# A change to a kernel

A Trainium2 kernel in raw Bass. Each change is traced through the code before it is run; then its result is given, and at the end why.

## The inputs

From the reference program:

~~~python
kernel_name = 'mk_xattn_ffn_d1_seqx_r8_d5d75f'
~~~

The reference program's inputs, by name, type and shape:

~~~text
x: float32 [8, 56, 128]
ctx_1024: float32 [8, 1500, 128]
L0_xattn_Wq: float32 [128, 1024]
L0_xattn_Wk: float32 [128, 1024]
L0_xattn_Wv: float32 [128, 1024]
L0_xattn_Wo: float32 [1024, 128]
L0_ffn_phi_w: float32 [2048, 128]
L0_ffn_phi_b: float32 [2048]
L0_ffn_expert_w: float32 [64, 128, 128]
L0_ffn_expert_b: float32 [64, 128]
~~~

## The kernel

This version passes the check below. Parts that the changes do not touch are left out, as marked.

~~~python
from contextlib import ExitStack
import concourse.bass as bass
from concourse import mybir
F32 = mybir.dt.float32
F32R = mybir.dt.float32r
ALU = mybir.AluOpType
ACT = mybir.ActivationFunctionType
AX = mybir.AxisListType
def xattn_softmoe_kernel(
    nc: bass.Bass,
    x: bass.AP,
    ctx_1024: bass.AP,
    Wq: bass.AP,
    Wk: bass.AP,
    Wv: bass.AP,
    Wo: bass.AP,
    phi_w: bass.AP,
    phi_b: bass.AP,
    expert_w: bass.AP,
    expert_b: bass.AP,
    out: bass.AP,
):
    B, T, D = x.shape
    M = ctx_1024.shape[1]
    INNER = Wq.shape[1]
    DH = 64
    HEADS = INNER // DH
    ROWS = HEADS * T
    NT = ROWS // 128
    NC = 12
    CK = M // NC
    KB = 3
    KW = M // KB
    CPB = NC // KB
    PAIRS = B // 2
    PT = 2 * T
    TOK = B * T
    EPS = 1e-5
    SCALE = DH ** -0.5
    N_EXP, _, H = expert_w.shape
    SLOTS = phi_w.shape[0]
    P_SLOT = SLOTS // N_EXP
    NS = SLOTS // 128
    EPT = 128 // P_SLOT
    NQ = TOK // PT
    LC = SLOTS // 512
    BW = 256
    BR = SLOTS // BW
    assert ROWS == NT * 128 and NT == 7 and M == NC * CK and KW <= 512 and D == 128
    GROUPS = ((0, 2), (2, 5), (5, 7))
    NG = len(GROUPS)
    NP = 5
    PLACES = ((0, 1, 2, 3, 4, 0, 1), (3, 4, 0, 1, 2, 3, 4))
    def wait(eng, sem, value):
        if isinstance(value, int) and value <= 0:
            return
        eng.wait_ge(sem, value)
    with ExitStack() as ctx:
        def sem(name):
            return ctx.enter_context(nc.semaphore(name))
        def sb(name, shape, dt=F32):
            return ctx.enter_context(nc.sbuf_tensor(name, shape, dt))
        scores = ctx.enter_context(nc.psum_tensor("scores", [128, KB, 512], F32))
        turned = ctx.enter_context(nc.psum_tensor("turned", [128, 2, 512], F32))
        acc = ctx.enter_context(nc.psum_tensor("acc", [128, 512], F32))
        misc = ctx.enter_context(nc.psum_tensor("misc", [128, 2, 512], F32))
# ... lines 67 to 80 left out
        def at(name, shape, dt, address):
            return nc.alloc_sbuf_tensor_at(name, shape, dt, offset=address)
        def nbytes(shape):
            n = 4
            for d in shape[1:]:
                n *= d
            return n
        def take(name, shape, dt=F32):
            address = place[0]
            place[0] += (nbytes(shape) + 31) // 32 * 32
            return at(name, shape, dt, address), address
        pT_h, pT_h_at = take("pT_h", [128, NP, NC, 128], F32R)
        pT_l, pT_l_at = take("pT_l", [128, NP, NC, 128], F32R)
        TILE = nbytes([1, NC, 128])
# ... lines 95 to 109 left out
        qk_raw, qk_raw_at = take("qk_raw", [D, HEADS, T])
        logit1, logit1_at = take("logit1", [PT, SLOTS])
        ctx_raw, raw_at = take("ctx_raw", [CK, NC, D])
        ctx_nh, ctx_nl, ctx_th, ctx_tl = [ctx_nh0, ctx_nh1], [ctx_nl0, ctx_nl1], [ctx_th0, ctx_th1], [ctx_tl0, ctx_tl1]
        qk_h, qk_l = [qk_h0, qk_h1], [qk_l0, qk_l1]
        wvo, _ = take("wvo", [D, HEADS, D])
# ... lines 116 to 122 left out
        rden_row = nc.dram_tensor("rden_row", [NG, 128, 3], F32, kind="Internal").ap()
# ... lines 124 to 131 left out
        wk_sb = at("wk_sb", [D, INNER], F32, pT_h_at + KB4)
# ... lines 133 to 136 left out
        wo_sb = at("wo_sb", [128, HEADS // 2, D], F32, pT_h_at + 3 * TILE + KB4)
        wvT = at("wvT", [128, HEADS // 2, D], F32, pT_h_at + 3 * TILE + 2 * KB4)
        AHEAD = (6, 7, 2, 3, 4, 5)
        QKB = nbytes([1, HEADS, T])
        NA = T * len(AHEAD)
# ... lines 142 to 173 left out
        wk_in = sem("wk_in")
# ... lines 175 to 181 left out
        xn_ready = sem("xn_ready")
        xnT_pe = sem("xnT_pe")
        xnT_dve = sem("xnT_dve")
        setup_pe = sem("setup_pe")
        setup_act = sem("setup_act")
        setup_dve = sem("setup_dve")
        ctx0_in = [sem(f"ctx0_in{k}") for k in range(KB)]
        ctx_in = sem("ctx_in")
        ctx_nat = sem("ctx_nat")
        nat_hi = sem("nat_hi")
        ctxT_pe = sem("ctxT_pe")
        ctxT_hi = sem("ctxT_hi")
        ctxT_lo = sem("ctxT_lo")
        qk_pe = sem("qk_pe")
        qk_hi = sem("qk_hi")
        qk_lo = sem("qk_lo")
        wqk_hi = sem("wqk_hi")
        wqk_lo = sem("wqk_lo")
        xa_hi = sem("xa_hi")
        xa_lo = sem("xa_lo")
        ahead_pe = sem("ahead_pe")
        ahead_act = sem("ahead_act")
        qkb_hi = sem("qkb_hi")
# ... lines 205 to 280 left out
        S0, S1, S2, T0, T1, ACC, M0, M1 = range(8)
        def bank(k):
            return [scores[:, 0, :], scores[:, 1, :], scores[:, 2, :], turned[:, 0, :],
                    turned[:, 1, :], acc[:, :], misc[:, 0, :], misc[:, 1, :]][k]
        RING = (T0, T1, S1, S2)
        LOGIT_BANKS = ((M0, M0, M1, M0), (M0, M0, M1, M0), (M0, M1, M0, M1), RING)
        SLOT_BANKS = (S0, ACC, M1, M0)
        def blocks4(ap, w=128):
            return ap[:, 0:4 * w].rearrange("p (h c) -> p h c", h=4)
        def rounds_of_qk(t):
            return min(4, -(-(-(-128 * (t + 1) // T)) // 4))
        LAST = PAIRS - 1
        HALF = SLOTS // 2
        QUARTER = SLOTS // 4
        EPB = N_EXP // LC
        PARTS = ((0, LAST), (LAST, NQ))
        ROW_PARTS = ((0, 112), (112, CK))
        block = ctx.enter_context(nc.Block())
        @block.sync
        def _(sp):
            sp.dma_start(x_sb[:, :, :], x_v).then_inc(x_in, 16)
            sp.dma_start(wk_sb[:, :], Wk).then_inc(wk_in, 16)
            def load_ctx(b):
                sp.wait_ge(ctxT_pe, KB * b)
                sp.wait_ge(ctx_nat, b)
                sp.dma_start(ctx_raw[:, :, :], ctx_v[b]).then_inc(ctx_in, 16)
            def spread_rden(n, a, grp):
                t0, t1 = GROUPS[grp]
                w = t1 - t0
                row = rden_row[grp].rearrange("r t -> (r t)")[0:128 * w]
                sp.wait_ge(rden_dve, n)
                sp.dma_start(row.rearrange("(r t) -> r t", t=w), rden[:, a * NT + t0:a * NT + t1]).then_inc(rden_out, 16)
                sp.wait_ge(rden_out, 16 * n)
                wait(sp, oT_dve, n - 1)
                sp.dma_start(rbc[:, 0:128 * w], row.partition_broadcast(128)).then_inc(rbc_in, 16)
            load_ctx(1)
            sp.wait_ge(bias_zero, 1)
            for p in (0, 32):
                sp.dma_start(b_raw[p:p + BR, :], phi_b.rearrange("(c e) -> c e", c=BR)).then_inc(bias_in, 16)
            for b in range(B):
                if b > 0:
                    spread_rden(NG * b, (b + 1) % 2, 2)
                spread_rden(NG * b + 1, b % 2, 0)
                if b + 2 < B:
                    load_ctx(b + 2)
                spread_rden(NG * b + 2, b % 2, 1)
                if b == 1:
                    sp.wait_ge(ahead_pe, HEADS)
                    sp.dma_start(phi_sb[:, :, :], phi_w.rearrange("(k p) d -> p k d", p=128)).then_inc(phi_in, 16)
            sp.wait_ge(turned_pe, KB * B * NT)
            eb_v = expert_b.rearrange("(k n) h -> n k h", n=EPT)
            for n in range(EPT):
                sp.dma_start(eb[n * P_SLOT:(n + 1) * P_SLOT, :, :],
                             eb_v[n].partition_broadcast(P_SLOT)).then_inc(eb_in, 16)
            sp.wait_ge(pv_pe, NG * B)
            sp.dma_start(ew[:, :, :], expert_w.rearrange("n d h -> d n h")).then_inc(ew_in, 16)
            for part, (q0, q1) in enumerate(PARTS):
                sp.wait_ge(out_dve, part + 1)
                sp.dma_start(out_v[:, q0:q1, :], out_sb[:, q0:q1, :]).then_inc(stored, 16)
            sp.wait_ge(stored, 16 * len(PARTS))
        @block.gpsimd
        def _(pool):
# ... lines 343 to 348 left out
                             fill=1.0, base=0, pattern=[[-1, 128]],
                             channel_multiplier=1).then_inc(ident_ready, 1)
            pool.wait_ge(ident_ready, 1)
            gp.tensor_tensor(pick[:, :], ident[:, 0:BR], ident[:, 32:32 + BR], ALU.add).then_inc(pick_ready, 1)
            def split_ctx(b, a, first=False):
                if first:
                    for k in range(KB):
                        pool.wait_ge(ctx0_in[k], 16 * len(ROW_PARTS))
                else:
                    pool.wait_ge(ctx_in, 16 * b)
                wait(pool, pv_pe, NG * (b - 1))
                gp.tensor_tensor(ctx_nh[a][:, :, :].rearrange("p j d -> p (j d)"),
                                 ctx_raw[:, :, :].rearrange("p j d -> p (j d)"),
                                 zero[0:CK, :].broadcast_to([CK, NC * D]), ALU.add).then_inc(nat_hi, 1)
                pool.wait_ge(nat_hi, b + 1)
                gp.tensor_tensor(ctx_nl[a][:, :, :], ctx_raw[:, :, :],
                                 ctx_nh[a][:, :, :].bitcast(F32), ALU.subtract).then_inc(ctx_nat, 1)
            def split_qk(b):
                a = b % 2
                if b == 1:
                    pool.wait_ge(qk_lo, 4)
                    raw = qk_raw[:, :, :]
                else:
                    pool.wait_ge(ahead_act, HEADS)
                    pool.wait_ge(scores_pe, KB * NT * (b - 1))
                    raw = ahead[:, AHEAD.index(b), :, :]
                gp.tensor_tensor(qk_h[a][:, :, :], raw, zero[:, :].unsqueeze(2).broadcast_to([D, HEADS, T]),
                                 ALU.add).then_inc(qkb_hi, 1)
# ... lines 377 to 379 left out
            def split_weights():
                pool.wait_ge(setup_act, 5)
                pool.wait_ge(setup_dve, 3)
                pool.wait_ge(xnT_dve, 2)
                gp.tensor_tensor(wqk_h[:, :, :], wqk[:, :, :], zero[:, :].unsqueeze(2).broadcast_to([D, HEADS, D]),
# ... lines 385 to 395 left out
            def root(n, q0, q1):
                pool.wait_ge(ln_var, n + 1)
                gp.tensor_tensor(lnrs[:, q0:q1], lnvar[:, q0:q1], neghalf[0:PT, q0:q1],
                                 ALU.pow).then_inc(ln_rs, 1)
            def by_expert(ap):
                return ap[:, :].rearrange("p (n s) -> p n s", n=N_EXP)
            def dispatch_shift(q):
                pool.wait_ge(dmax_dve, 2 * (q + 1))
                if q == 1:
                    pool.wait_ge(qkb_lo, B - 1)
                gp.tensor_tensor(by_expert(disp[q]), by_expert(logit[q]),
                                 dmax[q][:, :].unsqueeze(2).broadcast_to([PT, N_EXP, P_SLOT]),
                                 ALU.subtract).then_inc(dsub_pool, 1)
            def dispatch_scale(q):
                pool.wait_ge(drec_dve, q + 1)
                gp.tensor_tensor(by_expert(disp[q]), by_expert(disp[q]),
                                 dsum[q][:, :].unsqueeze(2).broadcast_to([PT, N_EXP, P_SLOT]),
                                 ALU.mult).then_inc(disp_pool, 1)
            def combine_scale(q, end=SLOTS):
                pool.wait_ge(crec_dve, q + 1)
                part = comb[q][:, 0:end].rearrange("p (n s) -> p n s", s=P_SLOT)
                gp.tensor_tensor(part, part,
                                 csum[q][:, :].unsqueeze(1).broadcast_to([PT, end // P_SLOT, P_SLOT]),
                                 ALU.mult).then_inc(comb_pool, 1)
            def combine_shift(q, n0=0, n1=N_EXP):
                pool.wait_ge(cmax_dve, q + 1)
                if q == LAST:
                    pool.wait_ge(last_dsub, LC)
                gp.tensor_tensor(by_expert(comb[q])[:, n0:n1, :], by_expert(logit[q])[:, n0:n1, :],
                                 cmax[q][:, :].unsqueeze(1).broadcast_to([PT, n1 - n0, P_SLOT]),
                                 ALU.subtract).then_inc(csub_pool, 1)
            def last_scale(c):
                e0, e1 = EPB * c, EPB * c + EPB
                pool.wait_ge(last_drec, c + 1)
                gp.tensor_tensor(by_expert(disp[LAST])[:, e0:e1, :], by_expert(disp[LAST])[:, e0:e1, :],
                                 dsum[LAST][:, e0:e1].unsqueeze(2).broadcast_to([PT, EPB, P_SLOT]),
                                 ALU.mult).then_inc(last_disp, 1)
            def slot_root(r):
                pool.wait_ge(mv_dve, r + 1)
                ks = slice(4 * r, 4 * r + 4)
                gp.tensor_scalar(xt_nb[:, ks], xt_mv[:, ks, 0], -1.0, None, ALU.mult)
                gp.tensor_scalar(xt_var[:, ks], xt_mv[:, ks, 1], EPS, None, ALU.add).then_inc(var_pool, 1)
                pool.wait_ge(var_pool, r + 1)
                gp.tensor_tensor(xt_rs[:, ks], xt_var[:, ks], neghalf[:, 0:4], ALU.pow).then_inc(rs_pool, 1)
                pool.wait_ge(rs_pool, r + 1)
                gp.tensor_tensor(xt_nb[:, ks], xt_nb[:, ks], xt_rs[:, ks], ALU.mult).then_inc(nb_pool, 1)
# ... lines 442 to 496 left out
        def _(pe):
            mm = nc.tensor.matmul
            tr = nc.tensor.transpose
            def turn_ctx(b, k, m, first=False):
                if first:
                    pe.wait_ge(ctx0_in[k], 16 * len(ROW_PARTS))
                else:
                    pe.wait_ge(ctx_in, 16 * b)
                for c in range(CPB):
                    last = tr(misc[:, m, CK * c:CK * c + CK], ctx_raw[:, CPB * k + c, :], ident[0:CK, 0:CK])
                last.then_inc(ctxT_pe, 1)
            def make_qk(r, k):
                for c in range(4):
                    last = mm(bank(k)[:, PT * c:PT * c + PT], wqk[:, 4 * r + c, :],
                              xnT[:, 0:PT], start=True, stop=True)
                last.then_inc(qk_pe, 1)
            def ahead_head(h, m):
                o = misc[:, m, 0:NA]
                mm(o, wqk_h[:, h, :], xa_h[:, :], start=True, stop=False)
                mm(o, wqk_h[:, h, :], xa_l[:, :], start=False, stop=False)
                mm(o, wqk_l[:, h, :], xa_h[:, :], start=False, stop=True).then_inc(ahead_pe, 1)
            def turn_weight(w, half, k):
                for c in range(4):
                    j = 4 * half + c
                    last = tr(bank(k)[:, 128 * c:128 * c + 128], w[:, 128 * j:128 * j + 128], ident[:, :])
                last.then_inc(setup_pe, 1)
            def head_products(wT, right, r, k):
                p = DH * (r % 2)
                for c in range(4):
                    j = r // 2 * 4 + c
                    last = mm(bank(k)[:, 128 * c:128 * c + 128], wT[p:p + DH, j, :],
                              right[p:p + DH, j, :], start=True, stop=True)
                last.then_inc(setup_pe, 1)
            def head_pairs(wT, right, r, k0, k1):
                for c in range(4):
                    j = r // 2 * 4 + c
                    first = mm(bank(k0)[:, 128 * c:128 * c + 128], wT[0:DH, j, :], right[0:DH, j, :],
                               start=True, stop=True)
                    if c == 3:
                        first.then_inc(setup_pe, 1)
                    second = mm(bank(k1)[:, 128 * c:128 * c + 128], wT[DH:128, j, :], right[DH:128, j, :],
                                start=True, stop=True)
                second.then_inc(setup_pe, 1)
            def keep_busy(n):
                for _ in range(n):
                    mm(bank(ACC)[:, :].rearrange("p (c r) -> p c r", c=4), ident[:, :],
                       ident[:, :].unsqueeze(1).broadcast_to([128, 4, 128]), start=True, stop=True)
            def turn_xn(q0, q1):
                for q in range(q0, q1):
                    last = tr(bank(ACC)[:, PT * q:PT * q + PT], xn[:, q, :], ident[0:PT, 0:PT])
                last.then_inc(xnT_pe, 1)
            pe.wait_ge(ident_ready, 1)
            keep_busy(2)
            pe.wait_ge(wq_in, 16)
            turn_weight(wq_sb, 0, S0)
            turn_weight(wq_sb, 1, S1)
            pe.wait_ge(wk_in, 16)
            turn_weight(wk_sb, 0, S2)
            turn_weight(wk_sb, 1, T0)
            pe.wait_ge(xn_ready, 1)
            turn_xn(0, 1)
            turn_ctx(0, 0, 1, first=True)
            pe.wait_ge(setup_act, 3)
            pe.wait_ge(setup_dve, 1)
            head_pairs(wqT, wkT, 0, T1, S0)
            turn_ctx(0, 1, 0, first=True)
            pe.wait_ge(setup_act, 4)
            pe.wait_ge(setup_dve, 2)
            pe.wait_ge(xnT_dve, 1)
            make_qk(0, ACC)
            def make_scores(g, a, t):
                wait(pe, exp_act, g)
                rows = slice(128 * t, 128 * t + 128)
                hi = qk_h[a][:, :, :].rearrange("p h t -> p (h t)")[:, rows]
                lo = qk_l[a][:, :, :].rearrange("p h t -> p (h t)")[:, rows]
                for k in range(KB):
                    o = scores[:, k, 0:KW]
                    keys = slice(KW * k, KW * k + KW)
                    if g == 0:
                        pe.wait_ge(ctxT_lo, k + 1)
                        if k == 0:
                            turn_ctx(0, 2, 1, first=True)
                    mm(o, hi, ctx_th[a][:, keys], start=True, stop=False)
                    mm(o, hi, ctx_tl[a][:, keys], start=False, stop=False)
                    mm(o, lo, ctx_th[a][:, keys], start=False, stop=True).then_inc(scores_pe, 1)
            def turn_probs(g, u, k):
                m = (KB * u + k) % 2
                wait(pe, pT_lo, KB * g + k - 1)
                if k == 0:
                    pe.wait_ge(exp_act, g + 1)
                for c in range(CPB):
                    j = CPB * k + c
                    last = tr(turned[0:CK, m, 128 * c:128 * c + 128], prob[u][:, CK * j:CK * j + CK],
                              ident[:, :])
                last.then_inc(turned_pe, 1)
            def context_product(b, grp, chunks, by_bank=False):
                a = b % 2
                t0, t1 = GROUPS[grp]
# ... lines 595 to 611 left out
            def spread_last_rden():
                t0, t1 = GROUPS[2]
                for t in range(t0, t1):
                    last = tr(misc[:, 0, 128 * (t - t0):128 * (t - t0) + 128],
                              rden[:, NT + t:NT + t + 1].broadcast_to([128, 128]), ident[:, :])
                last.then_inc(rbc_pe, 1)
            def project(r):
                for h in range(8 * r, 8 * r + 8):
                    last = mm(misc[:, 1, 0:PT].rearrange("p (b t) -> p b t", b=2), wvo[:, h, :],
                              oT[:, :, h, :], start=(h == 0), stop=(h == HEADS - 1))
                return last
            def turn_phi(n, k):
                for c in range(4):
                    last = tr(bank(k)[:, 128 * c:128 * c + 128], phi_sb[:, 4 * n + c, :], ident[:, :])
                last.then_inc(phi_pe, 1)
            def turn_y(q, k):
                pe.wait_ge(y_act, q + 1)
                tr(bank(k)[0:PT, 0:D], yT[:, PT * q:PT * q + PT], ident[:, :]).then_inc(yturn_pe, 1)
            def turn_x2n(q, k):
                pe.wait_ge(x2n_dve, q + 1)
                tr(bank(k)[:, 0:PT], x2n[:, q, :], ident[0:PT, 0:PT]).then_inc(x2nT_pe, 1)
            def logits(q, c):
                o = bank(LOGIT_BANKS[q][c])[0:PT, :]
                mm(o, x2nT[:, PT * q:PT * q + PT], phiT[:, 512 * c:512 * c + 512], start=True, stop=False)
                for e in range(512 // BW):
                    row = 512 // BW * c + e
                    last = mm(o[:, BW * e:BW * e + BW], pick[:, row:row + 1].broadcast_to([128, PT]),
                              b_hl[:, :], start=False, stop=(e == 512 // BW - 1))
                last.then_inc(logit_pe, 1)
            def mid_step(b, t):
# ... lines 642 to 650 left out
                if b == 1 and t == 5:
                    pe.wait_ge(ctxT_lo, KB * (b + 2))
                    ahead_head(13, 0)
                if b in (4, 6) and t == 0:
# ... lines 655 to 666 left out
            def end_step(b, t):
# ... lines 668 to 673 left out
                if 1 <= t <= 3 and b < B - 1:
                    if t > 1:
                        pe.wait_ge(ctxT_lo, KB * (b + 1) + t - 1)
                    elif b == 1:
                        pe.wait_ge(ahead_act, 3)
# ... lines 679 to 699 left out
                if b == 2 and t == 5:
                    pe.wait_ge(ctxT_lo, KB * (b + 2))
                    turn_phi(2, M0)
                if b == 2 and t == 6:
                    pe.wait_ge(phi_cp, 3)
                    turn_phi(3, M0)
                if b in (3, 5) and t == 4:
                    pe.wait_ge(ctxT_lo, KB * (b + 2))
                    pe.wait_ge(x2nT_act, i)
                    pe.wait_ge(phi_cp, LC)
# ... lines 710 to 731 left out
            def share(b, t):
                if t == 0:
                    return (b - 1, 1, range(6, NC)) if b > 0 else None
                if t <= 2:
                    return (b - 1, 2, range(6 * t - 6, 6 * t)) if b > 0 else None
                if t == 6:
                    return (b, 1, range(6)) if b < B - 1 else (b, 1, range(NC))
                if b == 0:
                    return (b, 0, range(6 * t - 24, 6 * t - 18)) if t > 3 else None
                return (b, 0, range(4 * t - 12, 4 * t - 8))
            def half(b, first=False):
                i, a = b // 2, b % 2
                for t in range(NT):
                    g = b * NT + t
                    before = g > 0
                    u = (g + 1) % 2
                    if t == 0 and b > 0:
                        pe.wait_ge(ctxT_lo, KB * (b + 1))
                        pe.wait_ge(qkb_lo, b)
                    if b == 0:
                        pe.wait_ge(qk_lo, rounds_of_qk(t))
                    make_scores(g, a, t)
                    if g == 1:
                        pe.wait_ge(setup_act, 5)
                        pe.wait_ge(setup_dve, 3)
                    if before:
                        turn_probs(g - 1, u, 0)
                        turn_probs(g - 1, u, 1)
                    mid_step(b, t)
                    if first:
                        if t == 0:
                            make_qk(1, M0)
                            head_pairs(wqT, wkT, 2, T0, T1)
                            pe.wait_ge(qk_lo, 1)
                            pe.wait_ge(xn_ready, 2)
                            turn_xn(1, NQ)
                        if t == 1:
                            pe.wait_ge(xnT_dve, 2)
                            pe.wait_ge(wvo_in, 32)
                            turn_weight(wv_sb, 0, ACC)
                            pe.wait_ge(qk_lo, 2)
                            turn_weight(wv_sb, 1, M0)
                            make_qk(2, M1)
                        if t == 2:
                            pe.wait_ge(setup_act, 6)
                            pe.wait_ge(setup_dve, 4)
                            head_products(wvT, wo_sb, 0, ACC)
                            make_qk(3, M0)
                            pe.wait_ge(qk_lo, 3)
                            head_products(wvT, wo_sb, 2, M1)
                        if t == 3:
                            pe.wait_ge(setup_act, 7)
                            head_products(wvT, wo_sb, 1, ACC)
                            pe.wait_ge(qk_lo, 4)
                            turn_ctx(1, 0, 0)
                            pe.wait_ge(setup_dve, 5)
                            head_products(wvT, wo_sb, 3, M1)
                        if t == 4:
                            pe.wait_ge(setup_dve, 6)
                            turn_ctx(1, 1, 1)
                            pe.wait_ge(ctxT_lo, KB + 1)
                            turn_ctx(1, 2, 0)
                            pe.wait_ge(setup_act, 8)
                    part = share(b, t)
# ... lines 796 to 805 left out
            def slots_in(q, r):
                for k in range(4 * r, 4 * r + 4):
                    last = mm(bank(SLOT_BANKS[r])[:, 128 * (k % 4):128 * (k % 4) + 128],
                              disp[q][:, 128 * k:128 * k + 128], x2n[:, q, :],
                              start=(q == 0 and k % 4 == 0), stop=(q == LAST),
                              skip_group_check=True)
                if q == LAST:
                    last.then_inc(xt_pe, 1)
# ... lines 814 to 829 left out
            G = B * NT
# ... lines 831 to 867 left out
            def turn_xt(r):
                pe.wait_ge(combT_act, 8 + r + 1)
                pe.wait_ge(tanh_act, 4 * r + 4)
                for c in range(4):
                    last = tr(bank(RING[r])[:, 128 * c:128 * c + 128], xt[:, 4 * r + c, :], ident[:, :])
                last.then_inc(xtT_pe, 1)
            def experts(r):
                pe.wait_ge(xtT_act, r + 1)
                for k in range(4 * r, 4 * r + 4):
                    for e in range(EPT):
                        p = slice(P_SLOT * e, P_SLOT * e + P_SLOT)
                        last = mm(bank(SLOT_BANKS[r])[p, 128 * (k % 4):128 * (k % 4) + 128],
                                  xtT[:, k, p], ew[:, EPT * k + e, :], start=True, stop=True)
                last.then_inc(yt_pe, 1)
            def combine(part, r):
                pe.wait_ge(yt_dve, max(r, part) + 1)
                q0, q1 = PARTS[part]
                for k in range(4 * r, 4 * r + 4):
                    for q in range(q0, q1):
                        last = mm(bank(SLOT_BANKS[part])[0:PT, H * (q - q0):H * (q - q0) + H],
                                  combT[:, k, PT * q:PT * q + PT], yt[:, k, :],
                                  start=(k == 0 and q == q0), stop=(k == NS - 1), skip_group_check=True)
                if r == 3:
                    last.then_inc(y2_pe, 1)
# ... lines 892 to 905 left out
            for r in range(4):
                pe.wait_ge(combT_act, 12 + r + 1)
                combine(1, r)
        @block.scalar
        def _(act):
            act.dma_start(wq_sb[:, :], Wq).then_inc(wq_in, 16)
            for k in range(KB):
                chunks = slice(CPB * k, CPB * k + CPB)
                for p0, p1 in ROW_PARTS:
                    act.dma_start(ctx_raw[p0:p1, chunks, :], ctx_v[0][p0:p1, chunks, :]).then_inc(ctx0_in[k], 16)
            act.dma_start(wv_sb[:, :], Wv).then_inc(wvo_in, 16)
            act.dma_start(wo_sb[:, :, :], Wo.rearrange("(j p) n -> p j n", p=128)).then_inc(wvo_in, 16)
            def copy_out(n, dst, k, scale=None):
                act.wait_ge(setup_pe, n)
                if scale:
                    return nc.scalar.mul(dst, blocks4(bank(k)), scale).then_inc(setup_act, 1)
                return nc.scalar.copy(dst, blocks4(bank(k))).then_inc(setup_act, 1)
            def hi_ctx(b, a, k, m):
                act.wait_ge(ctxT_pe, KB * b + (k + 1))
                nc.scalar.copy(ctx_th[a][:, KW * k:KW * k + KW], misc[:, m, 0:KW]).then_inc(ctxT_hi, 1)
            def hi_qk(r, k):
                act.wait_ge(qk_pe, r + 1)
                both = bank(k)[:, 0:4 * PT].rearrange("p (h b t) -> p b h t", h=4, b=2)
                nc.scalar.copy(qk_raw[:, 4 * r:4 * r + 4, :], both[:, 1])
                nc.scalar.copy(qk_h[0][:, 4 * r:4 * r + 4, :], both[:, 0]).then_inc(qk_hi, 1)
            def copy_head(h, m):
                act.wait_ge(ahead_pe, h + 1)
                nc.scalar.copy(ahead[:, :, h, :],
                               misc[:, m, 0:NA].rearrange("p (b t) -> p b t", t=T)).then_inc(ahead_act, 1)
            def hi_probs(g, u, t, k):
                act.wait_ge(turned_pe, KB * g + (k + 1))
                nc.scalar.copy(pT_h[0:CK, PLACES[g // NT % 2][t], CPB * k:CPB * k + CPB, :],
                               turned[0:CK, (KB * u + k) % 2, :].rearrange("p (c r) -> p c r", c=CPB)
                               ).then_inc(pT_hi, 1)
            def exp_tile(g, u, a, t):
                act.wait_ge(negmax_dve, g + 1)
                nc.scalar.activation(prob[u][:, :].rearrange("p (k w) -> p k w", k=KB), scores[:, :, 0:KW],
                                     ACT.Exp, bias=negmax[:, u:u + 1],
                                     accum_out=den[:, a * NT + t:a * NT + t + 1]).then_inc(exp_act, 1)
            def copy_y(q):
                act.wait_ge(y_pe, q + 1)
                nc.scalar.copy(yT[:, PT * q:PT * q + PT], misc[:, 1, 0:PT]).then_inc(y_act, 1)
            def copy_last_rbc():
                act.wait_ge(rbc_pe, 1)
                act.wait_ge(oT_dve, NG * B - 1)
                nc.scalar.copy(rbc[:, 0:256], misc[:, 0, 0:256]).then_inc(rbc_act, 1)
            def copy_phi(n, k):
                act.wait_ge(phi_pe, n + 1)
                nc.scalar.copy(phiT[:, 512 * n:512 * n + 512], bank(k)).then_inc(phi_cp, 1)
            def copy_x2nT(q, k):
                act.wait_ge(x2nT_pe, q + 1)
                nc.scalar.copy(x2nT[:, PT * q:PT * q + PT], bank(k)[:, 0:PT]).then_inc(x2nT_act, 1)
            def copy_logits(q, c):
                act.wait_ge(logit_pe, LC * q + c + 1)
                if q == LAST:
                    act.wait_ge(last_dsub, c + 1)
                nc.scalar.copy(logit[q][:, 512 * c:512 * c + 512],
                               bank(LOGIT_BANKS[q][c])[0:PT, :]).then_inc(logit_act, 1)
            def copy_combT(q):
                for r in range(4):
                    act.wait_ge(combT_pe, 4 * q + r + 1)
                    nc.scalar.copy(combT[:, 4 * r:4 * r + 4, PT * q:PT * q + PT],
                                   blocks4(bank(RING[r]), PT)).then_inc(combT_act, 1)
            def dispatch_exp(q):
                act.wait_ge(dsub_pool, q + 1)
                nc.scalar.activation(disp[q][:, :], disp[q][:, :], ACT.Exp).then_inc(dexp_act, 1)
            def last_dispatch_exp(c):
                cols = slice(512 * c, 512 * c + 512)
                act.wait_ge(last_dsub, c + 1)
                nc.scalar.activation(disp[LAST][:, cols], disp[LAST][:, cols], ACT.Exp).then_inc(last_dexp, 1)
            def combine_exp(q):
                act.wait_ge(csub_pool, NQ + 1 if q == LAST else q + 1)
                nc.scalar.activation(comb[q][:, :], comb[q][:, :], ACT.Exp).then_inc(cexp_act, 1)
            def mid_step(b, t):
# ... lines 980 to 1025 left out
            def half(b, first=False):
                i, a = b // 2, b % 2
                for t in range(NT):
                    g = b * NT + t
                    u = g % 2
                    before = g > 0
                    if before:
                        hi_probs(g - 1, 1 - u, (t - 1) % NT, 0)
                    exp_tile(g, u, a, t)
                    mid_step(b, t)
                    if before:
                        hi_probs(g - 1, 1 - u, (t - 1) % NT, 1)
                        hi_probs(g - 1, 1 - u, (t - 1) % NT, 2)
                    if first:
                        if t == 0:
                            copy_out(7, wqk[:, 8:16:2, :], T0, SCALE)
                        if t == 1:
                            copy_out(9, wvT[:, 0:4, :], ACC)
                            hi_qk(2, M1)
                        if t == 2:
                            copy_out(11, wvo[:, 0:8:2, :], ACC)
                            hi_qk(3, M0)
                        if t == 3:
                            copy_out(13, wvo[:, 1:8:2, :], ACC)
                            hi_ctx(1, 1, 0, 0)
                        if t == 4:
                            hi_ctx(1, 1, 1, 1)
                            hi_ctx(1, 1, 2, 0)
                    else:
                        end_step(b, t)
            copy_out(1, wqT[:, 0:4, :], S0)
            copy_out(2, wqT[:, 4:8, :], S1)
            copy_out(3, wkT[:, 0:4, :], S2)
            hi_ctx(0, 0, 0, 1)
            copy_out(5, wqk[:, 0:8:2, :], T1, SCALE)
            hi_ctx(0, 0, 1, 0)
            hi_qk(0, ACC)
            hi_ctx(0, 0, 2, 1)
            hi_qk(1, M0)
            for b in range(B):
                half(b, first=(b == 0))
            G = B * NT
            hi_probs(G - 1, 1, NT - 1, 0)
            hi_probs(G - 1, 1, NT - 1, 1)
            copy_last_rbc()
            hi_probs(G - 1, 1, NT - 1, 2)
# ... lines 1072 to 1085 left out
            def tanh_slots(r):
                act.wait_ge(nb_pool, r + 1)
                for k in range(4 * r, 4 * r + 4):
                    nc.scalar.activation(xt[:, k, :], xt[:, k, :], ACT.Tanh, bias=xt_nb[:, k:k + 1],
                                         scale=xt_rs[:, k:k + 1]).then_inc(tanh_act, 1)
            def copy_xtT(r):
                act.wait_ge(xtT_pe, r + 1)
                nc.scalar.copy(xtT[:, 4 * r:4 * r + 4, :], blocks4(bank(RING[r]))).then_inc(xtT_act, 1)
            tanh_slots(0)
            tanh_slots(1)
# ... lines 1096 to 1104 left out
        def _(dve):
            v = nc.vector
            def layernorm(n, src, q0, q1):
                for q in range(q0, q1):
                    s = v.bn_stats(lnbuf[:, q, :], src[:, q, :])
                s.then_inc(ln_stat, 1)
                dve.wait_ge(ln_stat, n + 1)
                for q in range(q0, q1):
                    s = v.bn_aggr(lnmv[:, q, :], lnbuf[:, q, :])
                s.then_inc(ln_mv, 1)
                dve.wait_ge(ln_mv, n + 1)
                v.tensor_scalar_add(lnvar[:, q0:q1], lnmv[:, q0:q1, 1], EPS).then_inc(ln_var, 1)
            def layernorm_apply(n, src, dst, q0, q1, done):
                dve.wait_ge(ln_rs, n + 1)
                for q in range(q0, q1):
                    s = v.tensor_scalar(dst[:, q, :], src[:, q, :], lnmv[:, q, 0:1], lnrs[:, q:q + 1],
                                        ALU.subtract, ALU.mult)
                s.then_inc(done, 1)
# ... lines 1123 to 1125 left out
            layernorm_apply(0, x_sb, xn, 0, 1, xn_ready)
            def copy_out(n, dst, k, scale=None):
                dve.wait_ge(setup_pe, n)
                if scale:
                    return v.tensor_scalar(dst, blocks4(bank(k)), scale, None, ALU.mult).then_inc(setup_dve, 1)
                return v.tensor_copy(dst, blocks4(bank(k))).then_inc(setup_dve, 1)
            def lo_ctx(b, a, k, m):
                dve.wait_ge(ctxT_hi, KB * b + (k + 1))
                cols = slice(KW * k, KW * k + KW)
                v.tensor_tensor(ctx_tl[a][:, cols], misc[:, m, 0:KW], ctx_th[a][:, cols].bitcast(F32),
                                ALU.subtract).then_inc(ctxT_lo, 1)
            def lo_qk(r, k):
                dve.wait_ge(qk_hi, r + 1)
                both = bank(k)[:, 0:4 * PT].rearrange("p (h b t) -> p b h t", h=4, b=2)
                hs = slice(4 * r, 4 * r + 4)
                v.tensor_tensor(qk_l[0][:, hs, :], both[:, 0], qk_h[0][:, hs, :].bitcast(F32),
                                ALU.subtract).then_inc(qk_lo, 1)
            def row_max(g, u):
                for k in range(KB):
                    dve.wait_ge(scores_pe, KB * g + (k + 1))
                    m = v.tensor_reduce(bankmax[:, u, k:k + 1], scores[:, k, 0:KW], AX.X, ALU.max)
                m.then_inc(bmax_dve, 1)
                dve.wait_ge(bmax_dve, g + 1)
                v.tensor_reduce(negmax[:, u:u + 1], bankmax[:, u, :], AX.X, ALU.max,
                                negate=True).then_inc(negmax_dve, 1)
            def lo_probs(g, u, t, k):
                dve.wait_ge(pT_hi, KB * g + (k + 1))
                dst = slice(CPB * k, CPB * k + CPB)
                place = PLACES[g // NT % 2][t]
                v.tensor_tensor(pT_l[0:CK, place, dst, :],
                                turned[0:CK, (KB * u + k) % 2, :].rearrange("p (c r) -> p c r", c=CPB),
                                pT_h[0:CK, place, dst, :].bitcast(F32), ALU.subtract).then_inc(pT_lo, 1)
            def invert(b, grp):
                t0, t1 = GROUPS[grp]
                tiles = slice(b % 2 * NT + t0, b % 2 * NT + t1)
                dve.wait_ge(exp_act, b * NT + t1)
                v.reciprocal(rden[:, tiles], den[:, tiles]).then_inc(rden_dve, 1)
# ... lines 1163 to 1178 left out
            def residual(q):
                dve.wait_ge(yturn_pe, q + 1)
                v.tensor_tensor(x_sb[:, q, :], x_sb[:, q, :], misc[0:PT, 1, 0:D], ALU.add).then_inc(x1_dve, 1)
                dve.wait_ge(x1_dve, q + 1)
                layernorm(q + 2, x_sb, q, q + 1)
            def by_expert(ap):
                return ap.rearrange("p (n s) -> p n s", s=P_SLOT)
            def by_slot(ap):
                return ap.rearrange("p (n s) -> p s n", s=P_SLOT)
            def dispatch_max(q, part):
                dve.wait_ge(logit_act, LC * q + 2 * part + 2)
                half_n = slice(N_EXP // 2 * part, N_EXP // 2 * part + N_EXP // 2)
                v.tensor_reduce(dmax[q][:, half_n], by_expert(logit[q][:, :])[:, half_n, :], AX.X,
                                ALU.max).then_inc(dmax_dve, 1)
            def combine_max_part(q, part):
                dve.wait_ge(logit_act, LC * (q + 1))
                dst = half_stat if part else cmax[q]
                v.tensor_reduce(dst[:, :], by_slot(logit[q][:, HALF * part:HALF * part + HALF]), AX.X,
                                ALU.max).then_inc(cmax_part, 1)
                if part:
                    dve.wait_ge(cmax_part, 2 * (q + 1))
                    v.tensor_tensor(cmax[q][:, :], cmax[q][:, :], half_stat[:, :], ALU.max).then_inc(cmax_dve, 1)
            def combine_max(q):
                dve.wait_ge(logit_act, LC * (q + 1))
                v.tensor_reduce(cmax[q][:, :], by_slot(logit[q][:, :]), AX.X, ALU.max).then_inc(cmax_dve, 1)
            def dispatch_sum(q, part):
                dve.wait_ge(dexp_act, q + 1)
                half_n = slice(N_EXP // 2 * part, N_EXP // 2 * part + N_EXP // 2)
                v.tensor_reduce(dsum[q][:, half_n], by_expert(disp[q][:, :])[:, half_n, :], AX.X,
                                ALU.add).then_inc(dsum_dve, 1)
                if part:
                    dve.wait_ge(dsum_dve, 2 * (q + 1))
                    v.reciprocal(dsum[q][:, :], dsum[q][:, :]).then_inc(drec_dve, 1)
            def combine_sum_part(q, part):
                dve.wait_ge(cexp_act, q + 1)
                dst = half_stat if part else csum[q]
                v.tensor_reduce(dst[:, :], by_slot(comb[q][:, HALF * part:HALF * part + HALF]), AX.X,
                                ALU.add).then_inc(csum_part, 1)
                if part:
                    dve.wait_ge(csum_part, 6 if q == LAST else 2 * (q + 1))
                    v.tensor_tensor(csum[q][:, :], csum[q][:, :], half_stat[:, :], ALU.add).then_inc(csum_dve, 1)
                    dve.wait_ge(csum_dve, q + 1)
                    v.reciprocal(csum[q][:, :], csum[q][:, :]).then_inc(crec_dve, 1)
            def combine_sum(q):
                dve.wait_ge(cexp_act, q + 1)
                v.tensor_reduce(csum[q][:, :], by_slot(comb[q][:, :]), AX.X, ALU.add).then_inc(csum_dve, 1)
                dve.wait_ge(csum_dve, q + 1)
                v.reciprocal(csum[q][:, :], csum[q][:, :]).then_inc(crec_dve, 1)
            def last_part(c):
                cols, experts = slice(512 * c, 512 * c + 512), slice(EPB * c, EPB * c + EPB)
                return (by_expert(bank(LOGIT_BANKS[LAST][c])[0:PT, :]), by_expert(disp[LAST][:, cols]),
                        dmax[LAST][:, experts], dsum[LAST][:, experts])
            def last_shift(c):
                lg, dp, mx, _ = last_part(c)
                dve.wait_ge(logit_pe, LC * LAST + c + 1)
                v.tensor_reduce(mx, lg, AX.X, ALU.max).then_inc(last_dmax, 1)
                dve.wait_ge(last_dmax, c + 1)
                v.tensor_tensor(dp, lg, mx.unsqueeze(2).broadcast_to([PT, EPB, P_SLOT]),
                                ALU.subtract).then_inc(last_dsub, 1)
            def last_sum(c):
                _, dp, _, sm = last_part(c)
                dve.wait_ge(last_dexp, c + 1)
                v.tensor_reduce(sm, dp, AX.X, ALU.add).then_inc(last_dsum, 1)
                dve.wait_ge(last_dsum, c + 1)
                v.reciprocal(sm, sm).then_inc(last_drec, 1)
# ... lines 1244 to 1268 left out
            def half(b, first=False):
                i, a = b // 2, b % 2
                for t in range(NT):
                    g = b * NT + t
                    u = g % 2
                    if t == 1 and not first:
                        normalise(b - 1, 1)
                    if t == 3 and not first:
                        normalise(b - 1, 2)
                    if t == 6:
                        normalise(b, 0)
                    row_max(g, u)
                    if g > 0:
                        lo_probs(g - 1, 1 - u, (t - 1) % NT, 0)
                    if t == 0 and not first:
                        invert(b - 1, 2)
                    if t == 2:
                        invert(b, 0)
                    if t == 5:
                        invert(b, 1)
                    if 2 <= t <= 4 and b < B - 1 and not first:
                        lo_ctx(b + 1, 1 - a, t - 2, 0)
                    ffn_step(b, t)
                    if g > 0:
                        lo_probs(g - 1, 1 - u, (t - 1) % NT, 1)
                        lo_probs(g - 1, 1 - u, (t - 1) % NT, 2)
                    if first:
                        if t == 0:
                            lo_qk(1, M0)
                            copy_out(8, wqk[:, 9:16:2, :], T1, SCALE)
                            copy_xnT(1, NQ)
                        if t == 1:
                            copy_out(10, wvT[:, 4:8, :], M0)
                            lo_qk(2, M1)
                        if t == 2:
                            lo_qk(3, M0)
                            copy_out(12, wvo[:, 8:16:2, :], M1)
                        if t == 3:
                            lo_ctx(1, 1, 0, 0)
                            copy_out(14, wvo[:, 9:16:2, :], M1)
                        if t == 4:
                            lo_ctx(1, 1, 1, 1)
                            lo_ctx(1, 1, 2, 0)
            def copy_xnT(q0, q1):
                dve.wait_ge(xnT_pe, 2 if q0 else 1)
                v.tensor_copy(xnT[:, PT * q0:PT * q1], bank(ACC)[:, PT * q0:PT * q1]).then_inc(xnT_dve, 1)
            copy_out(4, wkT[:, 4:8, :], T0)
            copy_xnT(0, 1)
            layernorm_apply(1, x_sb, xn, 1, NQ, xn_ready)
# ... lines 1318 to 1324 left out
            G = B * NT
# ... lines 1326 to 1349 left out
            def add_expert_bias(r):
                dve.wait_ge(yt_pe, r + 1)
                v.tensor_tensor(yt[:, 4 * r:4 * r + 4, :], blocks4(bank(SLOT_BANKS[r])),
                                eb[:, 4 * r:4 * r + 4, :], ALU.add).then_inc(yt_dve, 1)
            def combine_scale_upper(q):
                dve.wait_ge(crec_dve, q + 1)
                upper = by_expert(comb[q][:, QUARTER:])
                v.tensor_tensor(upper, upper, csum[q][:, :].unsqueeze(1).broadcast_to([PT, 3 * N_EXP // 4, P_SLOT]),
                                ALU.mult).then_inc(comb_dve, 1)
# ... lines 1359 to 1384 left out
_INS = ['x', 'ctx_1024', 'L0_xattn_Wq', 'L0_xattn_Wk', 'L0_xattn_Wv', 'L0_xattn_Wo',
        'L0_ffn_phi_w', 'L0_ffn_phi_b', 'L0_ffn_expert_w', 'L0_ffn_expert_b']
_OUTS = [((8, 56, 128), 'float32')]
def kernel(**inputs):
# ... lines 1389 to 1394 left out
    for name in _INS:
        a = _np.ascontiguousarray(inputs[name])
        arrays[f"in_{name}_dram"] = a
        args.append(nc.dram_tensor(f"in_{name}_dram", a.shape, _mybir.dt.from_np(a.dtype), kind="ExternalInput").ap())
    for i, (shape, dtype) in enumerate(_OUTS):
        dt = _mybir.dt.from_np(_np.dtype(dtype))
        args.append(nc.dram_tensor(f"out_{i}_dram", shape, dt, kind="ExternalOutput").ap())
# ... lines 1402 to 1406 left out
~~~

## The check

Each version is built for the chip and then run in the instruction-level simulator with its race detector on. The run must end, and the outputs must be finite and agree with the reference within bounds. A version can fail by a data race, a semaphore race, a deadlock, NaN or inf, wrong values, a read of memory that it has not written, or a refusal by the build. The simulator fills memory that was never written with NaN and refuses most reads of bytes that still belong to an earlier tile. The race detector takes semaphore waits and drains, with what follows from them, as order. Queue order serves between TensorE's matmuls and transposes, except in the row-tile case below; on another engine it does not order a compute instruction's write after an earlier compute instruction's read, whatever the distance. It also counts as data races, when nothing orders them, two engines on one PSUM bank and 32-partition quadrant, reads included; two matmuls from different row tiles of one tiling mode into one bank and quadrant; and two Pool instructions in which different Q7 cores both read or both write the same 16 partitions, the cores being counted from each operand's start partition. A wait on an engine's compute instruction covers its earlier compute instructions. Most reads of SBUF or PSUM bytes last written under another tensor's name are refused, padding included.

## Change 1, to the kernel above

~~~diff
--- before.py
+++ after.py
@@ -195,6 +195,7 @@
         qk_pe = sem("qk_pe")
         qk_hi = sem("qk_hi")
         qk_lo = sem("qk_lo")
+        qk_cp = sem("qk_cp")
         wqk_hi = sem("wqk_hi")
         wqk_lo = sem("wqk_lo")
         xa_hi = sem("xa_hi")
@@ -299,7 +300,7 @@
         @block.sync
         def _(sp):
             sp.dma_start(x_sb[:, :, :], x_v).then_inc(x_in, 16)
-            sp.dma_start(wk_sb[:, :], Wk).then_inc(wk_in, 16)
+            sp.dma_start(wk_sb[0:DH, :], Wk[0:DH, :]).then_inc(wk_in, 16)
             def load_ctx(b):
                 sp.wait_ge(ctxT_pe, KB * b)
                 sp.wait_ge(ctx_nat, b)
@@ -352,6 +353,7 @@
             gp.tensor_tensor(pick[:, :], ident[:, 0:BR], ident[:, 32:32 + BR], ALU.add).then_inc(pick_ready, 1)
             def split_ctx(b, a, first=False):
                 if first:
+                    pool.wait_ge(xn_ready, 2)
                     for k in range(KB):
                         pool.wait_ge(ctx0_in[k], 16 * len(ROW_PARTS))
                 else:
@@ -367,6 +369,7 @@
                 a = b % 2
                 if b == 1:
                     pool.wait_ge(qk_lo, 4)
+                    pool.wait_ge(qk_cp, 4)
                     raw = qk_raw[:, :, :]
                 else:
                     pool.wait_ge(ahead_act, HEADS)
@@ -520,13 +523,6 @@
                     j = 4 * half + c
                     last = tr(bank(k)[:, 128 * c:128 * c + 128], w[:, 128 * j:128 * j + 128], ident[:, :])
                 last.then_inc(setup_pe, 1)
-            def head_products(wT, right, r, k):
-                p = DH * (r % 2)
-                for c in range(4):
-                    j = r // 2 * 4 + c
-                    last = mm(bank(k)[:, 128 * c:128 * c + 128], wT[p:p + DH, j, :],
-                              right[p:p + DH, j, :], start=True, stop=True)
-                last.then_inc(setup_pe, 1)
             def head_pairs(wT, right, r, k0, k1):
                 for c in range(4):
                     j = r // 2 * 4 + c
@@ -550,7 +546,7 @@
             pe.wait_ge(wq_in, 16)
             turn_weight(wq_sb, 0, S0)
             turn_weight(wq_sb, 1, S1)
-            pe.wait_ge(wk_in, 16)
+            pe.wait_ge(wk_in, 32)
             turn_weight(wk_sb, 0, S2)
             turn_weight(wk_sb, 1, T0)
             pe.wait_ge(xn_ready, 1)
@@ -564,6 +560,8 @@
             pe.wait_ge(setup_dve, 2)
             pe.wait_ge(xnT_dve, 1)
             make_qk(0, ACC)
+            pe.wait_ge(ctxT_lo, 1)
+            turn_ctx(0, 2, 1, first=True)
             def make_scores(g, a, t):
                 wait(pe, exp_act, g)
                 rows = slice(128 * t, 128 * t + 128)
@@ -573,11 +571,13 @@
                     o = scores[:, k, 0:KW]
                     keys = slice(KW * k, KW * k + KW)
                     if g == 0:
+                        pe.wait_ge(ctxT_hi, k + 1)
+                    mm(o, hi, ctx_th[a][:, keys], start=True, stop=False)
+                    if g == 0:
                         pe.wait_ge(ctxT_lo, k + 1)
-                        if k == 0:
-                            turn_ctx(0, 2, 1, first=True)
-                    mm(o, hi, ctx_th[a][:, keys], start=True, stop=False)
                     mm(o, hi, ctx_tl[a][:, keys], start=False, stop=False)
+                    if g == 0:
+                        pe.wait_ge(qk_lo, 1)
                     mm(o, lo, ctx_th[a][:, keys], start=False, stop=True).then_inc(scores_pe, 1)
             def turn_probs(g, u, k):
                 m = (KB * u + k) % 2
@@ -748,7 +748,9 @@
                     if t == 0 and b > 0:
                         pe.wait_ge(ctxT_lo, KB * (b + 1))
                         pe.wait_ge(qkb_lo, b)
-                    if b == 0:
+                    if g == 0:
+                        pe.wait_ge(qk_hi, 1)
+                    elif b == 0:
                         pe.wait_ge(qk_lo, rounds_of_qk(t))
                     make_scores(g, a, t)
                     if g == 1:
@@ -763,6 +765,7 @@
                             make_qk(1, M0)
                             head_pairs(wqT, wkT, 2, T0, T1)
                             pe.wait_ge(qk_lo, 1)
+                            pe.wait_ge(qk_cp, 1)
                             pe.wait_ge(xn_ready, 2)
                             turn_xn(1, NQ)
                         if t == 1:
@@ -770,22 +773,23 @@
                             pe.wait_ge(wvo_in, 32)
                             turn_weight(wv_sb, 0, ACC)
                             pe.wait_ge(qk_lo, 2)
+                            pe.wait_ge(qk_cp, 2)
                             turn_weight(wv_sb, 1, M0)
                             make_qk(2, M1)
                         if t == 2:
+                            pe.wait_ge(setup_dve, 4)
+                            make_qk(3, M0)
                             pe.wait_ge(setup_act, 6)
-                            pe.wait_ge(setup_dve, 4)
-                            head_products(wvT, wo_sb, 0, ACC)
-                            make_qk(3, M0)
                             pe.wait_ge(qk_lo, 3)
-                            head_products(wvT, wo_sb, 2, M1)
+                            pe.wait_ge(qk_cp, 3)
+                            head_pairs(wvT, wo_sb, 0, ACC, M1)
                         if t == 3:
+                            pe.wait_ge(qk_lo, 4)
+                            pe.wait_ge(qk_cp, 4)
+                            turn_ctx(1, 0, 0)
                             pe.wait_ge(setup_act, 7)
-                            head_products(wvT, wo_sb, 1, ACC)
-                            pe.wait_ge(qk_lo, 4)
-                            turn_ctx(1, 0, 0)
                             pe.wait_ge(setup_dve, 5)
-                            head_products(wvT, wo_sb, 3, M1)
+                            head_pairs(wvT, wo_sb, 2, ACC, M1)
                         if t == 4:
                             pe.wait_ge(setup_dve, 6)
                             turn_ctx(1, 1, 1)
@@ -909,6 +913,7 @@
         @block.scalar
         def _(act):
             act.dma_start(wq_sb[:, :], Wq).then_inc(wq_in, 16)
+            act.dma_start(wk_sb[DH:128, :], Wk[DH:128, :]).then_inc(wk_in, 16)
             for k in range(KB):
                 chunks = slice(CPB * k, CPB * k + CPB)
                 for p0, p1 in ROW_PARTS:
@@ -926,8 +931,10 @@
             def hi_qk(r, k):
                 act.wait_ge(qk_pe, r + 1)
                 both = bank(k)[:, 0:4 * PT].rearrange("p (h b t) -> p b h t", h=4, b=2)
-                nc.scalar.copy(qk_raw[:, 4 * r:4 * r + 4, :], both[:, 1])
                 nc.scalar.copy(qk_h[0][:, 4 * r:4 * r + 4, :], both[:, 0]).then_inc(qk_hi, 1)
+            def copy_qk(r, k):
+                both = bank(k)[:, 0:4 * PT].rearrange("p (h b t) -> p b h t", h=4, b=2)
+                nc.scalar.copy(qk_raw[:, 4 * r:4 * r + 4, :], both[:, 1]).then_inc(qk_cp, 1)
             def copy_head(h, m):
                 act.wait_ge(ahead_pe, h + 1)
                 nc.scalar.copy(ahead[:, :, h, :],
@@ -1042,12 +1049,14 @@
                         if t == 1:
                             copy_out(9, wvT[:, 0:4, :], ACC)
                             hi_qk(2, M1)
+                            copy_qk(2, M1)
                         if t == 2:
+                            hi_qk(3, M0)
+                            copy_qk(3, M0)
                             copy_out(11, wvo[:, 0:8:2, :], ACC)
-                            hi_qk(3, M0)
                         if t == 3:
-                            copy_out(13, wvo[:, 1:8:2, :], ACC)
                             hi_ctx(1, 1, 0, 0)
+                            copy_out(13, wvo[:, 8:16:2, :], ACC)
                         if t == 4:
                             hi_ctx(1, 1, 1, 1)
                             hi_ctx(1, 1, 2, 0)
@@ -1061,7 +1070,9 @@
             hi_ctx(0, 0, 1, 0)
             hi_qk(0, ACC)
             hi_ctx(0, 0, 2, 1)
+            copy_qk(0, ACC)
             hi_qk(1, M0)
+            copy_qk(1, M0)
             for b in range(B):
                 half(b, first=(b == 0))
             G = B * NT
@@ -1302,7 +1313,7 @@
                             lo_qk(2, M1)
                         if t == 2:
                             lo_qk(3, M0)
-                            copy_out(12, wvo[:, 8:16:2, :], M1)
+                            copy_out(12, wvo[:, 1:8:2, :], M1)
                         if t == 3:
                             lo_ctx(1, 1, 0, 0)
                             copy_out(14, wvo[:, 9:16:2, :], M1)
~~~

### Trace

1. The hunks, in order.
- Adds semaphore `qk_cp`.
- SP loads `wk_sb` rows 0:64 only.
- Pool `split_ctx` with `first` also waits `xn_ready` 2.
- Pool `split_qk(1)` also waits `qk_cp` 4.
- `head_products` is removed.
- PE waits `wk_in` 32.
- `turn_ctx(0, 2, 1)` moves from inside `make_scores` to after `make_qk(0, ACC)`, behind `ctxT_lo` 1.
- In `make_scores`, for g == 0, the waits become `ctxT_hi`, `ctxT_lo` and `qk_lo`, each before the matmul that needs it.
- At g == 0 PE waits `qk_hi` 1 instead of `qk_lo`.
- PE t = 0 and 1 gain `qk_cp` 1 and 2. PE t = 2 and 3 are reordered and use `head_pairs` into ACC and M1.
- ACT loads `wk_sb` rows 64:128.
- `hi_qk` loses the `qk_raw` copy, which becomes `copy_qk` with `qk_cp`.
- ACT t = 1 to 3 and the preamble are reordered. ACT copy 13 takes `wvo[:, 8:16:2]`.
- DVE copy 12 takes `wvo[:, 1:8:2]`.

2. `wk_sb` in two halves. Each DMA increments `wk_in` by 16, one from SP and one from ACT. PE waits 32, the sum of both, so the wait is met only when both have landed; no other wait uses 16. The row ranges 0:64 and 64:128 cover all 128 partitions. This closes.

3. Pool wait on `xn_ready` 2. The increments are DVE `layernorm_apply(0, ...)` and `layernorm_apply(1, ...)`. The second needs `ln_rs` 2 from Pool's `root`. The Pool call order is in left-out lines, so whether that root precedes `split_ctx` cannot be read. On DVE, the apply follows `copy_out(4)` and `copy_xnT(0, 1)`, whose PE producers need `wk_in`, `xn_ready` 1 and earlier work, not the Pool split. No printed line forms a cycle.

4. The moved `turn_ctx(0, 2, 1)`. It overwrites M1, which held `turn_ctx(0, 0, 1)`. `pe.wait_ge(ctxT_lo, 1)` means DVE finished reading M1, and that DVE read waited on `ctxT_hi` 1, so ACT is finished too. The count of `ctxT_pe` is 1, 2, 3 as before, and ACT's `hi_ctx(0, 0, 2, 1)` waits 3. Closed.

5. Scores at g = 0. Are S0, S1 and S2 free? S0 last held the second `head_pairs` product (`setup_pe` 6), drained by the second `setup_dve` increment. S1 and S2 were drained by ACT copies 2 and 3. PE waited `setup_act` 4 and `setup_dve` 2 before `make_qk(0, ACC)`, which precedes. `hi` needs rows 0:128, that is heads 0 to 2 at T = 56, inside round 0, and `qk_hi` 1 covers it. `lo` comes after `qk_lo` 1. `ctx_th` for bank k comes after `ctxT_hi` k+1 and `ctx_tl` after `ctxT_lo` k+1. All reads have their writers ordered.

6. The weight products. The `setup_pe` values are 1 to 4, 5 and 6, 7 and 8, 9 and 10, then 11 (ACC) and 12 (M1), 13 (ACC) and 14 (M1). Pair r = 0 gives even heads 0:8:2 in ACC, read by ACT copy 11, and odd heads in M1, read by DVE copy 12 into `wvo[:, 1:8:2]`. Pair r = 2 gives 8:16:2 by ACT copy 13 and 9:16:2 by DVE copy 14. The heads match. The two row tiles go to different banks. ACC is freed by `setup_act` 6, then 7. M1 is freed by `qk_lo` 3 with `qk_cp` 3, then by `setup_dve` 5. `turn_ctx(1, 1, 1)` comes after `setup_dve` 6. At t = 3 PE issues `turn_ctx(1, 0, 0)` and then the pairs, and ACT consumes in that same order. No cycle.

7. Reuse of the banks of qk by PE. M0 after `make_qk(1, M0)` is overwritten by `turn_weight(wv_sb, 1, M0)` after `qk_lo` 2 and `qk_cp` 2. ACC is overwritten by `turn_xn(1, NQ)` after `qk_lo` 1 and `qk_cp` 1. M0 after round 3 is reused after `qk_lo` 4 and `qk_cp` 4. PE against both readers is ordered.

8. Question: are the two readers ordered against each other? Before the change, `hi_qk` issued the `qk_raw` copy first and the `qk_h` copy second, and only the second incremented `qk_hi`. A wait on it covers ACT's earlier instruction, so `lo_qk` read the bank after both ACT reads. Now `hi_qk` increments `qk_hi` and `copy_qk` follows:
`nc.scalar.copy(qk_raw[:, 4 * r:4 * r + 4, :], both[:, 1]).then_inc(qk_cp, 1)`.
It has no wait of its own. DVE has `dve.wait_ge(qk_hi, r + 1)` and then reads `both[:, 0]` of the same bank.

9. Round 1 by hand. ACT runs `hi_qk(1, M0)`, setting `qk_hi` to 2, then `copy_qk(1, M0)`, reading M0 on 128 partitions. DVE at t = 0, after `row_max(0, 0)`, runs `lo_qk(1, M0)`, which waits `qk_hi` 2 and reads M0 on 128 partitions. ACT does not wait for `qk_lo`, and the printed DVE lines never wait for `qk_cp`. With `qk_hi` at 2 both may read M0 together. `ffn_step(0, 0)` is not shown, yet nothing printed supplies an order.

10. Round 2. ACT runs `hi_qk(2, M1)` then `copy_qk(2, M1)` back to back. DVE runs `copy_out(10, ...)` then `lo_qk(2, M1)` on `qk_hi` 3, and no line lies between that wait and the read. Round 3 in M0 has the same shape. In round 0, `hi_ctx(0, 0, 2, 1)` lies between the two ACT copies; DVE's order there is left out, so that round stays undecided.

11. Do disjoint columns or the fact that both are reads save it? The Trainium skill's PSUM page says that ScalarE and VectorE on one bank and quadrant at once collide, read against read included, whether or not the bytes overlap. The check counts such a pair as a race. The new `qk_cp` waits on PE and Pool order only the later users, not DVE.

12. `split_qk(1)` reads `qk_raw` after `qk_cp` 4, so the SBUF side of the move is ordered.

13. Weighing. Weights, scores and bank reuse by PE close. The Pool wait depends on unseen order and shows no fault. The unordered reads of M0 and M1 by ACT `copy_qk` and DVE `lo_qk` in rounds 1 to 3 follow from the printed lines on every schedule. The forecast is a data race in the form of a PSUM bank conflict, expected first at round 0 or 1.

Verdict before the run: it fails with a data race (chance of passing: 5 in 100).

### Result

The version failed with a data race.

~~~text
PsumBankConflict: PSUM bank conflict (core 0): Activation READ(acc) and the earlier DVE READ(acc) both use PSUM bank 5, partitions 0-31, and nothing orders them: the earlier instruction is DVE instruction #20 and engine Activation is only synchronized with DVE instructions through #18.
Prior Instruction I-4444 : DVE TensorTensor wait:S[qk_hi]>=1 out=[dt.float32r@qk_l0_65_set:[[896, 128], [1, 224]]] in=[dt.float32@acc_set:[[512, 128], [112, 4], [1, 56]], dt.float32@qk_h0_63_set:[[896, 128], [1, 224]]] op=AluOpType.subtract  update:S[qk_lo]++1
Current Instruction I-3725 : ACT TensorCopy out=[dt.float32@qk_raw_66_set:[[896, 128], [1, 224]]] in=[dt.float32@acc_set+56:[[512, 128], [112, 4], [1, 56]]]  update:S[qk_cp]++1
~~~

## Trying a fix

Steps 8 and 10 found this. The message is round 0 in `acc`, bank 5: DVE #20 is `lo_qk(0, ACC)`, Activation is `copy_qk(0, ACC)`, synchronized only through #18. A `qk_lo` wait in `copy_qk` mends every round and leaves `lo_qk` early.

~~~diff
--- before.py
+++ after.py
@@ -934,4 +934,5 @@
                 nc.scalar.copy(qk_h[0][:, 4 * r:4 * r + 4, :], both[:, 0]).then_inc(qk_hi, 1)
             def copy_qk(r, k):
+                act.wait_ge(qk_lo, r + 1)
                 both = bank(k)[:, 0:4 * PT].rearrange("p (h b t) -> p b h t", h=4, b=2)
                 nc.scalar.copy(qk_raw[:, 4 * r:4 * r + 4, :], both[:, 1]).then_inc(qk_cp, 1)
~~~

`qk_lo` at r + 1 means that DVE has finished reading the bank, so all four pairs are ordered. The new risk is a cycle. Each `lo_qk` needs its `qk_hi`, raised before `copy_qk`; round 1 also needs `scores_pe` 3, which needs no later ACT work; rounds 2 and 3 need `pT_hi` increments already issued. Left-out DVE and Pool lines, or a fault hidden behind this one, keep some doubt. Chance of passing: 87 in 100.

The patched version passed the check.

The pass confirms that the `qk_lo` wait orders the four `copy_qk` reads after `lo_qk` and brings no deadlock or race in the check; the patched version was not run on a chip. The patch cures the fault and keeps the early `qk_hi`. It gives up ACT running on past an unfinished `lo_qk`: in round 1 `exp_tile` for g = 0 now queues behind DVE's read of M0. No other place needs mending.

## Why change 1 failed

The passing kernel issued the `qk_raw` copy before the copy that raises `qk_hi`. A wait on an engine's compute instruction covers its earlier compute instructions, so DVE read after both ACT reads.

The rule is the check's, and the Trainium skill's PSUM page backs it: a ScalarE read and a VectorE read on one bank and quadrant at the same time raise `PSUM_COLLISION` and mostly return wrong data. On a chip the fault would show only where the two reads overlap in time; no chip run is shown here.

The trace in hindsight. The forecast was right. Step 8 decided it: `hi_qk` now increments before the `qk_raw` copy, and `copy_qk` has no wait of its own. Step 10 left round 0 open because the DVE call is left out; the message settles it, inside step 13's "round 0 or 1". Rounds 1 to 3, which steps 9 and 10 found, are further places of the same fault, and the one wait in `copy_qk` orders them too. Step 3 rested on left-out Pool lines. The patched version passed with that `xn_ready` wait unchanged, so it caused no deadlock.

To carry over. When one instruction is moved behind the semaphore increment that used to cover it, check every instruction that relied on that semaphore, directly or through later waits, and that touches the same PSUM bank and quadrant or conflicts with the moved instruction over the bytes it reads or writes. Two reads by ScalarE and VectorE of one bank and quadrant need an order as well.
